# A change to a kernel

A Trainium2 kernel in raw Bass. Each change is traced through the code before it is run; then its result is given, and at the end why.

## The kernel

This version passes the check below. Parts that the changes do not touch are left out, as marked.

~~~python
from contextlib import ExitStack
import concourse.bass as bass
from concourse import mybir
F32, F16, F8, I32 = mybir.dt.float32, mybir.dt.float16, mybir.dt.float8e4, mybir.dt.int32
ACT = mybir.ActivationFunctionType
ALU = mybir.AluOpType
AXX = mybir.AxisListType.X
RMAX = bass.bass_isa.ReduceOp.max
P = 128
N = 1250
NT = -(-N // P)
NP_ = NT * P
D = 1024
KC = D // P
# ... lines 15 to 19 left out
BANK = 512
QUAD = 4
GS = 32
NG = NP_ // GS
GW = NT * GS
# ... lines 25 to 29 left out
X_SCALE = 2.0 ** 10
# ... lines 31 to 41 left out
NB = NG + 1
LO_UNIT = 256
PARTS = [1] * 4 + [2] * 10 + [3] * 5 + [2]
WK, WV, WQ, WO, WN0, WS0, WN1, WS1 = range(8)
NORM_AT = {1: 6 * BANK, 2: 7 * BANK, 3: 2 * BANK, 4: 2 * BANK, 5: 6 * BANK, 6: 6 * BANK}
MEAN_AT = 6 * BANK
DEG_AT = 7 * BANK
M_BANK = {5: 4, 6: 2, 7: 6}
def gps_kernel(nc, x, src_cols, dst_cols, dst_rows, Wself0, Wneigh0, b0, Wself1, Wneigh1, b1,
               Wq, bq_cols, Wk, bk, Wv, bv, Wo, bo, w_all, w1t, w2t, out):
    ctx = ExitStack()
    with ctx:
        def sb(name, shape, dt):
            return ctx.enter_context(nc.sbuf_tensor(name, shape, dt))
        named = {}
        def S(name):
            if name not in named:
                named[name] = ctx.enter_context(nc.semaphore(name))
            return named[name]
        XH = sb("XH", [P, 2, KC, NP_], F16)
        Zb = sb("Zb", [P, 2 * NT * D], F16)
        S0 = sb("S0", [P, 2 * KC * D], F16)
        S1 = sb("S1", [P, 2 * KC * D], F16)
        AT = sb("AT", [P, NT * NP_], F16)
        STREAM = sb("STREAM", [P, 4, D], F32)
        SPLIT = sb("SPLIT", [P, 2, D], F32)
# ... lines 68 to 74 stand in the diff
        iota_s = sb("iota_s", [P, P], F16)
        ones = sb("ones", [P, P], F32)
        key_m = sb("key_m", [P, ECP], F32)
        key_s = sb("key_s", [P, ECP], F32)
        bnd = sb("bnd", [P, NB], I32)
        NPW = sb("NPW", [P, 8, KC], F32)
        MW = sb("MW", [P, 2, HC], F32)
        st = sb("st", [P, 12], F32)
        mv = sb("mv", [P, 2], F32)
        AM = sb("AM", [P, 4], F32)
        widths = dict(
            magic=1, eps=1, first=NG, chunk1=2, chunk_left=2,
            ln_std=1, ln_rstd=1, p=8, s=8, sq0=1, sq1=1, norm_kv0=1, norm_kv1=1, a_kv0=1, a_kv1=1, c_kv0=1, c_kv1=1,
            sq_q=2, norm_q=2, sq5=5, norm5=5, bq=KC, bq2=KC, bqs=KC, a_q=1, c_q=1, kv_sq=1, norm_m=1, a_m=1,
            c_u=1, inv=1, tmp=1,
# ... lines 90 to 96 left out
        cols = sb("cols", [P, n_cols], F32)
        def col(name):
            return cols[:, first_col[name]:first_col[name] + widths[name]]
        def at(name, i):
            return cols[:, bass.ds(i + first_col[name], 1)]
# ... lines 102 to 109 stand in the diff
        raw = S0[:, :].bitcast(F32).rearrange("p (k n) -> p k n", k=KC)
        Wv_tail = Zb[:, 2 * KC * D:2 * KC * D + 4 * D].bitcast(F32).rearrange("p (k n) -> p k n", k=2)
        Wo_raw = S1[:, :].bitcast(F32).rearrange("p (k n) -> p k n", k=KC)
        qT = Zb[:, :].rearrange("p (h k n) -> p h k n", h=2, k=KC)
        Z = Zb[:, :].rearrange("p (h t n) -> p h t n", h=2, t=NT)
        stream16 = STREAM[:, :, :].rearrange("p a n -> p (a n)").bitcast(F16)
        n_hots = RING * QUAD
        hot_m = stream16[:, 0:n_hots * GW].rearrange("p (r n) -> p r n", r=n_hots)
        hot_s = stream16[:, n_hots * GW:n_hots * (GW + P)].rearrange("p (r n) -> p r n", r=n_hots)
        kv = AT[:, 0:8 * D].rearrange("p (r q n) -> p r q n", r=2, q=4)
        b_kv = AT[:, 8 * D:12 * D].bitcast(F32).rearrange("p (a n) -> p a n", a=2)
# ... lines 121 to 128 left out
        b_out = TMP[:, 1, :]
        u_out = HL[:, :, :, :].rearrange("p a b n -> p a (b n)").bitcast(F32)
        x1_in = AT[:, 0:4 * D].bitcast(F32).rearrange("p (r n) -> p r n", r=2)
        y_out = AT[:, 4 * D:8 * D].bitcast(F32).rearrange("p (r n) -> p r n", r=2)
        w1q = S0[:, :].bitcast(F8)[:, 0:KC * HID].rearrange("p (k n) -> p k n", k=KC)
# ... lines 134 to 140 left out
        x2T = XH[:, 0, :, :]
        x2_tile = SPLIT[:, 1, :].bitcast(F16).rearrange("p (r k n) -> p r k n", r=2, k=KC)
# ... lines 143 to 148 left out
        wq_d = [nc.dram_tensor(f"w{w + 1}q_scratch", (P, HC * D // 2), F16, kind="Internal").ap() for w in range(2)]
        def Wv_raw(kc):
            return STREAM[:, kc, :] if kc < 4 else SPLIT[:, kc - 4, :] if kc < 6 else Wv_tail[:, kc - 6, :]
        def wait(eng, name, count):
            if not isinstance(count, int) or count > 0:
                eng.wait_ge(S(name), count)
# ... lines 155 to 158 left out
        def tile_of(t):
            return bass.ds(t * P, P)
        def count_bank(g):
            return 2 + 4 * (g % 2) + (g // 2) % 2
        def parts_of(tile):
            return range(sum(PARTS[:tile]), sum(PARTS[:tile + 1]))
# ... lines 165 to 175 stand in the diff
        w_flat = [w1t.rearrange("r (q n) -> (r q) n", n=D), w2t]
        NPW_all = NPW[:, :, :].rearrange("p w k -> p (w k)")
        def quant_src(w, i, j):
# ... lines 179 to 181 left out
        def steps(eng, a, b, body):
            assert (b - a) % 2 == 0
            with eng.Fori(0, (b - a) // 2) as pair:
                for j in range(2):
                    body(pair * 2 + (a + j), j)
        def pairs(eng, a, b, body):
            with eng.Fori(a // 2, b // 2) as pair:
# ... lines 189 to 193 left out
        def _(sp):
            def load_x(t, slot):
                sp.dma_start(XIN[:, slot, :], rows(x, t)).then_inc(S(f"x_in{slot}"), 16)
            def load_split(dram, kc, slot, idx):
# ... lines 198 to 203 stand in the diff
                    load_x(1, 1)
            sp.dma_start(b_kv[:, 0, :], bk.partition_broadcast(P)).then_inc(S("bk_in"), 16)
            for kc in range(KC):
                sp.dma_start(Wv_raw(kc), Wv[kc * P:(kc + 1) * P, :]).then_inc(S(f"wv_in{kc // 2}"), 16)
            sp.wait_ge(S("ln_xn"), 1)
            load_x(2, 0)
            sp.dma_start(b_kv[:, 1, :], bv.partition_broadcast(P)).then_inc(S("bv_in"), 16)
            sp.dma_start(col("bq"), bq_cols).then_inc(S("bq_in"), 16)
            def kv_loads(t, j, first=False, split=False, more=True):
                if more:
                    sp.wait_ge(S("ln_xn"), t + 1)
                    load_x(t + 2, 1 - j)
                if split:
                    for n in range(2):
                        kc = 2 * (t - 4) + n
                        load_split(Wq, kc, n, KC * WQ + kc)
                for n in range(NORMS + KV_MEANS):
# ... lines 221 to 223 left out
                    wait(sp, "stream_used", (NORMS + KV_MEANS) * (t - 1) + n - 3)
# ... lines 225 to 240 left out
            sp.wait_ge(S("kv_ps"), NT)
# ... lines 242 to 245 left out
            sp.dma_start(TMP[:, 1, :], bo.partition_broadcast(P)).then_inc(S("b_out_in"), 16)
            def mean_loads(w, first, last):
                with sp.Fori(first // 4, last // 4) as i:
                    for j in range(4):
                        mean_load(w, 4 * i + j, j)
            sp.wait_ge(S("ln_xn"), NT)
# ... lines 252 to 255 left out
            for t in range(2):
                load_split(Wneigh0, t, t, 24 + t)
            def late_mean(k):
                sp.wait_ge(S("stream_used"), k + (8 * NORMS + U_FIRST))
                sp.dma_start(TMP[:, 0, :], rows(w_flat[1], k + (U_FIRST - HC))).then_inc(S("mean_in"), 16)
            def u_moves(t, j, split=True, x_too=True):
                late_mean(t)
                if split:
                    load_split(Wneigh0, t, j, 24 + t)
                sp.wait_ge(S("u"), t + 1)
                sp.dma_start(rows(u_d, t), u_out[:, j, :]).then_inc(S(f"u_out{j}"), 16)
                if x_too:
                    load_x(t + 2, j)
# ... lines 269 to 280 stand in the diff
                for n in range(4):
                    c = 32 * w + 4 * t + n
                    sp.wait_ge(S("quantized"), c + 1)
                    sp.dma_start(wq_d[w][:, bass.ds((4 * t + n) * (D // 2), D // 2)],
                                 q8_of[w][0][:, n % 2, :].bitcast(F16))\
# ... lines 286 to 291 left out
            load_split(Wneigh1, 0, 0, 40)
            def h_moves(t, j, more=True):
                if more:
                    load_split(Wneigh1, t + 1, 1 - j, 40 + 1 + t)
                quant_moves(0, t, j, more)
            steps(sp, 0, 6, h_moves)
            h_moves(6, 0)
            h_moves(7, 1, False)
            for t in range(2):
                sp.wait_ge(S(f"u_out{t}"), 16 * NT // 2)
# ... lines 302 to 312 left out
            sp.dma_start(S0[:, :], wq_d[0]).then_inc(S("w1q_in"), 16)
            sp.wait_ge(S("split_lo"), 56)
            def x1_moves(t, j, quant=True, more=True):
# ... lines 316 to 320 left out
                sp.dma_start(rows(x1_d, t), TMP[:, 1, :]).then_inc(S("x1_out"), 16)
# ... lines 322 to 344 left out
        def _(pool):
            nc.gpsimd.memset(ident[:, :], 0.0).then_inc(S("ident0"), 1)
            pool.wait_ge(S("ident0"), 1)
            nc.gpsimd.affine_select(out=ident[:, :], in_=ident[:, :], compare_op=ALU.not_equal, fill=1.0, base=0,
                                    pattern=[[-1, P]], channel_multiplier=1).then_inc(S("ident"), 1)
            nc.gpsimd.memset(zero[:, :], 0.0).then_inc(S("fills"), 1)
            nc.gpsimd.memset(ones[:, :], 1.0).then_inc(S("fills"), 1)
# ... lines 352 to 358 left out
            nc.gpsimd.iota(iota_m[:, :], [[1, GW]], base=0, channel_multiplier=0,
                           allow_small_or_imprecise_dtypes=True).then_inc(S("iotas"), 1)
            nc.gpsimd.iota(iota_s[:, :], [[1, P]], base=0, channel_multiplier=0,
                           allow_small_or_imprecise_dtypes=True).then_inc(S("iotas"), 1)
            nc.gpsimd.memset(one16[:, :], 1.0).then_inc(S("iotas"), 1)
# ... lines 364 to 367 left out
            pool.wait_ge(S("k_ps"), NT)
            nc.gpsimd.memset(qT[:, :, :, N:NP_], 0.0).then_inc(S("pad0"), 1)
            def x2_pool(t, j):
                pool.wait_ge(*x2T_in(t, j))
                wait(pool, "f1_ps", 8 * (t - 1))
                nc.gpsimd.tensor_copy(x2_tile[:, j, :, :], x2T[:, :, tile_of(t)]).then_inc(S("x2_tile"), 1)
# ... lines 374 to 376 left out
            steps(pool, 2, NT, x2_pool)
        @block.scalar
        def _(act):
            A = nc.scalar.activation
            def ln_std(t):
                act.wait_ge(S("ln_mv"), t + 1)
# ... lines 383 to 389 stand in the diff
                for h in range(2):
# ... lines 391 to 398 stand in the diff
                turn_rows(t, j)
            def norm(name, n, count):
                act.wait_ge(S("norm_ps"), count)
                A(col(name), ps[:, NORM_AT[count]:NORM_AT[count] + n], ACT.Sqrt).then_inc(S("norm"), 1)
            def split(dst, src, scale):
                A(dst, src, ACT.Copy, scale=scale).then_inc(S("split_hi"), 1)
            def split_chunk(dst, kc, slot, idx, scale):
                act.wait_ge(S(f"split_in{slot}"), 8 * (idx - KC * WQ - slot) + 16)
                alone(act)
                split(dst[:, kc, 0, :], SPLIT[:, slot, :], scale)
            def square(n, kc):
                if n == 0:
                    act.wait_ge(S(f"wk_in{kc}"), 16)
                else:
                    act.wait_ge(S(f"wv_in{kc // 2}"), 32)
                wait(act, "squared", 8 * n + kc - 3)
                A(kv[:, 1, kc % 4, :], Wv_raw(kc) if n else raw[:, kc, :], ACT.Square,
                  accum_out=NPW[:, n, kc:kc + 1]).then_inc(S("squared"), 1)
            def k_hi(t, j):
                act.wait_ge(S("k_t"), t + 1)
                A(kv[:, j, 0, :], TMP[:, 1, :], ACT.Relu).then_inc(S("k_hi"), 1)
            def v_hi(t, j):
# ... lines 421 to 457 stand in the diff
                        split_chunk(Wq_s, kc, n, KC * WQ + kc, at("s", WQ))
                if norms:
                    for n in range(NORMS + KV_MEANS):
                        if ln and n == 2:
                            ln_std(t + 2)
                        if ln and n == 3:
                            ln_hi(t + 2, j)
                        act.wait_ge(S(f"stream_in{n % 4}"), 32 * (t - 1) + 16 * (n // 4) + 16)
                        alone(act)
                        if n < NORMS:
                            total = NPW_all[:, bass.ds(WQ * KC + NORMS * (t - 1) + n, 1)]
                        else:
                            total = MW_all[:, bass.ds(KV_MEANS * (t - 1) + n - NORMS, 1)]
# ... lines 471 to 477 stand in the diff
            act.wait_ge(S("scales"), 3)
            for t in range(4, 8):
                kv_act(t, t % 2, split_too=True)
            kv_act(8, 0, ln=False)
            def add_up(c, slot, count):
                act.wait_ge(S(f"stream_in{slot}"), count)
                alone(act)
                A(STREAM[:, slot, :], STREAM[:, slot, :], ACT.Abs,
# ... lines 486 to 490 left out
            kv_act(9, 1, ln=False, norms=False)
            def q_hi(m, j):
                act.wait_ge(S("q_t"), m + 1)
                alone(act)
                A(qT[:, 0, m, 0:N], q_t[:, j, 0:N], ACT.Relu).then_inc(S("q_hi"), 1)
# ... lines 496 to 498 left out
            def m_hi(p, bank):
                act.wait_ge(S("m_ps"), p + 1)
                alone(act)
                A(M_s[:, p, 0, :], banks(bank), ACT.Copy, scale=col("a_m")).then_inc(S("m_hi"), 1)
# ... lines 503 to 506 left out
            for m in range(3):
                q_hi(m, m % 2)
                if m == 0:
                    act.wait_ge(S("kvT"), 16)
                    A(banks(6), kvT, ACT.Square, accum_out=col("kv_sq")).then_inc(S("kv_sq"), 1)
# ... lines 512 to 523 left out
            def counts_act(tile):
                for part in parts_of(tile):
# ... lines 526 to 529 left out
                    A(AT[:, (g // 4) * NP_:(g // 4 + 1) * NP_].rearrange("p (s n) -> p s n", s=NT)[
                        :, :, (g % 4) * GS:(g % 4 + 1) * GS],
                      ps[:, count_bank(g) * BANK:count_bank(g) * BANK + GW].rearrange("p (s n) -> p s n", s=NT),
                      ACT.Copy).then_inc(S("at"), 1)
            def late_sum(k):
                act.wait_ge(S("mean_in"), 16 * k + 16)
                A(TMP[:, 0, :], TMP[:, 0, :], ACT.Abs,
                  accum_out=MW_all[:, U_FIRST + k:U_FIRST + k + 1]).then_inc(S("stream_used"), 1)
            for t in range(NT):
                if t > 1:
                    split_chunk(weight(S0), t - 2, t % 2, 24 + t - 2, at("s", WN0))
                counts_act(t)
                late_sum(t)
            def z_act(name, t, bank, scale):
# ... lines 544 to 551 stand in the diff
                    z_act("z0", t - 1, 4 * ((t - 1) % 2), Z0_SCALE)
                if t < KC:
                    split_chunk(weight(S1), t, t % 2, 32 + t, at("s", WS0))
# ... lines 555 to 558 left out
            def h_act(t, j, split_too=True, first=False):
                if split_too:
                    split_chunk(weight(S0), t, j, 40 + t, at("s", WN1))
# ... lines 562 to 564 left out
                A(HL[:, j, 0, :], TMP[:, 1, :], ACT.Relu).then_inc(S("h_hi"), 1)
                wait(act, "h_sq", t)
                act.wait_ge(S("h_hi"), t + 1)
                alone(act)
# ... lines 569 to 574 stand in the diff
                h_act(t, t % 2)
            h_act(8, 0, False)
            h_act(9, 1, False)
            norm("norm_h", 1, 6)
            act.wait_ge(S("f_z1"), 1)
            def z1_act(t, j):
                split_chunk(weight(S1), t, j, 48 + t, at("s", WS1))
                z_act("z1", t, 4 * j, col("f_z1"))
            steps(act, 0, 8, z1_act)
            for t in range(8, NT):
                z_act("z1", t, 4 * (t % 2), col("f_z1"))
            def y_std(t):
                act.wait_ge(S("y_mv"), t + 1)
                A(col("y_std"), mv[:, 1:2], ACT.Sqrt, bias=col("eps")).then_inc(S("y_std"), 1)
            def y_round(t):
                act.wait_ge(S("y_sc"), t + 1)
                A(x2n, x2n, ACT.Identity, bias=col("magic"), scale=col("y_sc")).then_inc(S("r_magic"), 1)
            def x2T_act(t, j):
                act.wait_ge(S("r"), t + 1)
                nc.scalar.dma_start_transpose(x2T[:, :, tile_of(t)], r_rows[:, j, :]).then_inc(S(f"turned{j}"), 16)
# ... lines 595 to 600 left out
            def gelu(t, slot, part=range(8)):
                for n in part:
                    act.wait_ge(S("f1_ps"), 8 * t + n + 1)
                    alone(act)
                    A(hid[:, slot, n * BANK:(n + 1) * BANK], banks(n % 4, 1), ACT.Gelu,
                      scale=at("dq1", t)).then_inc(S("gelu"), 1)
            def hid_round(t, slot):
                act.wait_ge(S("g_sc"), t + 1)
                wait(act, "f2_ps", t - 1)
                for n in range(4):
                    piece = hid[:, slot, n * D:(n + 1) * D]
                    A(piece, piece, ACT.Identity, bias=col("magic"), scale=col("g_sc")).then_inc(S("g_magic"), 1)
# ... lines 613 to 637 left out
        def _(dve):
# ... lines 639 to 655 left out
            def ln_stats(t, j):
                dve.wait_ge(S(f"x_in{j}"), 8 * (t - j) + 16)
                wait(dve, "ln_lo", t)
                for n in range(2):
                    V.bn_stats(st[:, 6 * n:6 * n + 6], XIN[:, j, n * 512:(n + 1) * 512]).then_inc(S("ln_stats"), 1)
                dve.wait_ge(S("ln_stats"), 2 * t + 2)
                alone(dve)
# ... lines 663 to 668 stand in the diff
                                ALU.subtract, ALU.mult).then_inc(S("ln_xn"), 1)
            def ln_lo(t, j):
                dve.wait_ge(S("ln_hi"), t + 1)
# ... lines 672 to 679 stand in the diff
                                       ALU.mult, ALU.subtract).then_inc(S("split_lo"), 1)
            def split_chunk(dst, kc, slot, idx, scale):
                dve.wait_ge(S("split_hi"), idx + 1)
                V.scalar_tensor_tensor(dst[:, kc, 1, :], SPLIT[:, slot, :], scale, dst[:, kc, 0, :],
                                       ALU.mult, ALU.subtract).then_inc(S("split_lo"), 1)
            def weight_scale(n, w):
                dve.wait_ge(S("norm"), n + 1)
                pow2(at("p", w), col("norm_kv" + str(n)))
                link(V.reciprocal(at("s", w), at("p", w)))
                V.tensor_scalar(at("s", w), at("s", w), W_SCALE, None, ALU.mult).then_inc(S("scales"), 1)
                dve.wait_ge(S("scales"), n + 1)
            def bias_max(n):
                dve.wait_ge(S("bk_in" if n == 0 else "bv_in"), 16)
                link(V.tensor_reduce(col("a_kv" + str(n)), b_kv[:, n, :], AXX, ALU.max, apply_absolute_value=True))
            def kv_scale(n, w):
                a, c = col("a_kv" + str(n)), col("c_kv" + str(n))
                link(V.scalar_tensor_tensor(a, at("p", w), 2.0 ** 6, a, ALU.mult, ALU.add))
                range_scale(a, a)
                link(V.tensor_scalar(b_kv[:, n, :], b_kv[:, n, :], a, None, ALU.mult))
                times(c, at("p", w), a, 1.0 / XW)
# ... lines 700 to 717 stand in the diff
                V.tensor_tensor(kv[:, j, 3, :], TMP[:, 1, :], kv[:, j, 2, :],
                                ALU.subtract).then_inc(S("v_lo"), 1)
# ... lines 720 to 726 stand in the diff
            ln_xn(1, 1)
            weight_scale(0, WK)
# ... lines 729 to 755 stand in the diff
                        split_chunk(Wq_s, kc, n, KC * WQ + kc, at("s", WQ))
                if ln:
                    ln_stats(t + 2, j)
                    ln_xn(t + 2, j)
                    ln_lo(t + 2, j)
                v_dve(t, j)
            def other_scales(count, ws, norms):
                dve.wait_ge(S("norm"), count)
                pw, sw = col("p")[:, ws], col("s")[:, ws]
                pow2(pw, norms)
# ... lines 766 to 772 stand in the diff
            dve.wait_ge(S("stream_used"), KC + KV_MEANS)
            V.tensor_reduce(col("sq_q")[:, 0:1], NPW[:, WQ, :], AXX, ALU.add).then_inc(S("sq"), 1)
            kv_dve(3, 1)
            other_scales(3, slice(WQ, WQ + 1), col("norm_q")[:, 0:1])
            link(V.scalar_tensor_tensor(col("a_q"), at("p", WQ), 2.0 ** 6, col("norm_q")[:, 1:2],
                                        ALU.mult, ALU.add))
            range_scale(col("a_q"), col("a_q"))
            times(col("c_q"), at("p", WQ), col("a_q"), 1.0 / XW)
            V.tensor_scalar(col("bqs"), col("bq"), col("a_q"), None, ALU.mult).then_inc(S("c_q"), 1)
            dve.wait_ge(S("c_q"), 1)
            steps(dve, 4, 8, lambda t, j: kv_dve(t, j, split_too=True))
            kv_dve(8, 0, ln=False)
            dve.wait_ge(S("stream_used"), 8 * (NORMS + KV_MEANS))
            V.tensor_reduce(col("sq5"), NPW[:, WO:, :], AXX, ALU.add).then_inc(S("sq"), 1)
            kv_dve(9, 1, ln=False)
            other_scales(4, slice(WO, WS1 + 1), col("norm5"))
            def q_dve(m, j):
                dve.wait_ge(S("q_ps"), m + 1)
                wait(dve, "q_lo", m - 1)
                V.tensor_scalar(q_t[:, j, 0:N], banks(3 * j, cut=N), col("c_q"), at("bqs", m),
                                ALU.mult, ALU.add).then_inc(S("q_t"), 1)
                dve.wait_ge(S("q_hi"), m + 1)
                V.scalar_tensor_tensor(qT[:, 1, m, 0:N], q_t[:, j, 0:N], 0.0, qT[:, 0, m, 0:N],
                                       ALU.max, ALU.subtract).then_inc(S("q_lo"), 1)
            q_dve(0, 0)
            dve.wait_ge(S("kv_ps"), NT)
            dve.wait_ge(S("kvT0"), 1)
            for p in range(KC):
                for h in range(2):
                    r = slice(DH * h, DH * h + DH)
                    c = P * p + DH * h
                    V.tensor_copy(kvT[r, c:c + DH], ps[r, 6 * BANK + c:6 * BANK + c + DH]).then_inc(S("kvT"), 1)
# ... lines 805 to 820 left out
                link(V.tensor_scalar(a, col("first"), blk[:, 2 + g:3 + g], None, ALU.is_le))
                link(V.tensor_scalar(b, col("first"), blk[:, g:g + 1], None, ALU.is_ge))
# ... lines 823 to 836 left out
            both, cut, more = blk[:, 96:96 + NB], blk[:, 144:145], blk[:, 145:146]
# ... lines 838 to 861 left out
            def m_dve(p, bank):
                dve.wait_ge(S("m_hi"), p + 1)
                V.scalar_tensor_tensor(M_s[:, p, 1, :], banks(bank), col("a_m"), M_s[:, p, 0, :],
                                       ALU.mult, ALU.subtract).then_inc(S("m_lo"), 1)
# ... lines 866 to 897 left out
            dve.wait_ge(S("iotas"), 3)
# ... lines 899 to 905 left out
            def u_out_dve(t, j, first=False):
                dve.wait_ge(S("u_ps"), t + 1)
                dve.wait_ge(S(f"x_in{j}"), 80 + 8 * (t - j) + 16)
                if not first:
                    dve.wait_ge(S(f"u_out{j}"), 8 * (t - j))
# ... lines 911 to 913 left out
                V.tensor_tensor(u_out[:, j, :], u_out[:, j, :], b_out, ALU.add).then_inc(S("u"), 1)
# ... lines 915 to 927 left out
            def z_dve(name, t, bank, scale):
                dve.wait_ge(S(name + "_hi"), t + 1)
                V.scalar_tensor_tensor(Z[:, 1, t, :], banks(bank), scale, Z[:, 0, t, :],
                                       ALU.mult, ALU.subtract).then_inc(S(name + "_lo"), 1)
# ... lines 932 to 960 left out
            link(V.scalar_tensor_tensor(a, at("p", WS0), 2.0 ** 6, a, ALU.mult, ALU.add))
            link(V.scalar_tensor_tensor(a, at("p", WN0), 2.0 ** 6, a, ALU.mult, ALU.add))
            range_scale(a, a)
            link(V.tensor_scalar(b0s, b0s, a, None, ALU.mult))
            times(col("c_h"), at("p", WS0), a, 1.0 / XW)
            times(col("tmp"), at("p", WN0), a, 1.0 / (XW * Z0_SCALE))
            times(col("deg_h"), deg, col("tmp"))
            def quantize(w, t, n, first=False):
                q8, above = q8_of[w]
                dve.wait_ge(S(f"stream_in{n}"), stream_base[n] + 128 * w + 16 * t + 16)
                wait(dve, "quantized", 32 * w + 4 * t + n)
# ... lines 972 to 976 left out
                    dve.wait_ge(S(f"q8_out{n % 2}"), 256 * w + 32 * t + 16 * (n // 2))
                alone(dve)
                V.scalar_tensor_tensor(q8[:, n % 2, :], STREAM[:, n, :], col("nthr")[:, w:w + 1], above,
# ... lines 980 to 986 stand in the diff
                wait(dve, "h_lo", t)
# ... lines 988 to 993 stand in the diff
                dve.wait_ge(S("h_t1"), t + 1)
                V.scalar_tensor_tensor(TMP[:, 1, :], banks(2), col("c_h"), TMP[:, 0, :],
                                       ALU.mult, ALU.add).then_inc(S("h_t2"), 1)
                dve.wait_ge(S("h_hi"), t + 1)
                V.scalar_tensor_tensor(HL[:, j, 1, :], TMP[:, 1, :], 0.0, HL[:, j, 0, :],
                                       ALU.max, ALU.subtract).then_inc(S("h_lo"), 1)
            h_dve(0, 0, first=True, bank=4)
            h_dve(1, 1)
            steps(dve, 2, 8, h_dve)
# ... lines 1003 to 1013 left out
            times(col("c_x"), at("p", WS1), col("inv"), 1.0 / W_SCALE)
            times(col("tmp"), at("p", WN1), col("inv"), 1.0 / W_SCALE)
            link(V.reciprocal(col("inv"), f))
            times(col("tmp"), col("tmp"), col("inv"))
            times(col("deg_x"), deg, col("tmp"))
# ... lines 1019 to 1024 left out
            def x1_dve(t, j, quant=True, first=False, early=False, bank=0):
# ... lines 1026 to 1030 left out
                wait(dve, "r", t)
# ... lines 1032 to 1043 left out
                for n in range(2):
                    V.bn_stats(st[:, 6 * n:6 * n + 6], TMP[:, 1, n * 512:(n + 1) * 512]).then_inc(S("y_stats"), 1)
# ... lines 1046 to 1051 left out
                V.tensor_scalar(x2n, TMP[:, 1, :], mv[:, 0:1], col("y_rstd"),
                                ALU.subtract, ALU.mult).then_inc(S("x2n"), 1)
# ... lines 1054 to 1077 left out
            def hid_scale(t, slot):
                wait(dve, "g_sc", t)
                wait(dve, "y", t - 1)
# ... lines 1081 to 1116 left out
            steps(dve, 4, 8, ffn_dve)
# ... lines 1118 to 1121 left out
        def _(pe):
            mm = nc.tensor.matmul
            pe.sem_inc(S("free"), RING)
            def product(acc, left, right, ready=None, halves="split", between={}):
                passes = ((0, 0), (0, 1), (1, 0)) if ready is None else ((0, 0), (1, 0), (0, 1))
                for kc in range(KC):
                    if kc in between:
                        between[kc]()
                    for i, (l, r) in enumerate(passes):
                        if ready is not None and i != 1:
                            pe.wait_ge(S(halves + ("_lo" if r else "_hi")), ready + kc + 1)
                        for n in range(2):
                            last = mm(acc[:, n * BANK:(n + 1) * BANK], left(l, kc),
# ... lines 1135 to 1154 stand in the diff
                return lambda kc, r: w[:, kc, r, :]
            def kv_sum(t, j, first=False, last_rows=P):
                pe.wait_ge(S("k_lo"), t + 1)
                pe.wait_ge(S("v_lo"), t + 1)
                for p in range(KC):
                    c = slice(P * p, P * p + P)
                    for n, (a, b) in enumerate(((2, 0), (2, 1), (3, 0))):
                        last = mm(ps[:, 6 * BANK + P * p:6 * BANK + P * p + P], kv[0:last_rows, j, a, c],
                                  kv[0:last_rows, j, b, c], start=(first and n == 0 and p % 4 == 0),
                                  stop=(last_rows != P and n == 2), skip_group_check=True)
# ... lines 1165 to 1173 stand in the diff
            def v_pe(t, ready=None):
                wait(pe, "v_t", t)
                product(banks(4), of_x(t), of(Wv_s), ready).then_inc(S("v_ps"), 1)
            def kv_pe(t, j):
                k_pe(t, j)
                kv_sum(t - 1, 1 - j)
                v_pe(t)
# ... lines 1181 to 1197 stand in the diff
            k_pe(4, 0)
            kv_sum(3, 1)
            pe.wait_ge(S("norm"), 3)
            v_pe(4)
            kv_pe(5, 1)
            steps(pe, 6, 8, lambda t, j: kv_pe(t, j))
            kv_pe(8, 0)
            k_pe(9, 1)
            kv_sum(8, 0)
            pe.wait_ge(S("sq"), 5)
            total(4, col("sq5"), 5)
            v_pe(9)
            def q_pe(m, j, ready=None):
                wait(pe, "q_t", m - 1)
                mc = bass.ds(m * P, P)
                for kc in range(KC):
                    if ready is not None:
                        pe.wait_ge(S("split_lo"), ready + kc + 1)
                    for l, rs in ((0, (0, 1)), (1, (0,))):
                        for r in rs:
                            for a in range(0, N, BANK):
                                b = min(a + BANK, N)
                                last = mm(ps[:, 3 * j * BANK + a:3 * j * BANK + b], Wq_s[:, kc, l, mc],
                                          XH[:, r, kc, a:b], start=(kc == 0 and l == 0 and r == 0),
                                          stop=(kc == KC - 1 and l == 1))
                last.then_inc(S("q_ps"), 1)
            def m_pe(p, bank):
                for n in range(2):
                    last = mm(ps[:, (bank + n) * BANK:(bank + n + 1) * BANK], kvT[:, p * P:(p + 1) * P],
                              Wo_raw[:, p, n * BANK:(n + 1) * BANK], start=True, stop=True)
                last.then_inc(S("m_ps"), 1)
# ... lines 1229 to 1232 left out
            pe.wait_ge(S("k_t"), NT)
# ... lines 1234 to 1260 left out
            def count_pe(part):
# ... lines 1262 to 1265 left out
                if part != 1:
                    wait(pe, "at", part - 4)
# ... lines 1268 to 1292 left out
            def u_pe(t):
                wait(pe, "u", t - 1)
                product(banks(4 * (t % 2)), lambda l, p: qT[:, l, p, tile_of(t)], of(M_s), 0 if t == 0 else None, "m",
                        counts_between(t, {7: lambda: pe.wait_ge(S("m_lo"), 8)} if t == 0 else {}))\
                    .then_inc(S("u_ps"), 1)
            pe.wait_ge(S("iotas"), 3)
# ... lines 1299 to 1301 left out
            def z0_pe(t):
                wait(pe, "z0_lo", t - 1)
                product(banks(4 * (t % 2)), of_x(t), of(weight(S0)),
                        between=counts_between(NT + t)).then_inc(S("z0_ps"), 1)
# ... lines 1306 to 1311 left out
            def edge_sum(t, name, bank=0):
                for s in range(NT):
                    for r in range(2):
                        for n in range(2):
                            last = mm(banks(bank + n, 1), AT_tile(t, s),
                                      Z[:, r, s, n * BANK:(n + 1) * BANK], start=(s == 0 and r == 0),
                                      stop=(s == NT - 1 and r == 1))
                last.then_inc(S(name), 1)
            def s0_pe(t):
                wait(pe, "h_t2", t)
                product(banks(2), of_x(t), of(weight(S1))).then_inc(S("s0_ps"), 1)
            def h_pe(t, j, first=False):
                if not first:
                    wait(pe, "h_t1", t)
                edge_sum(t, "g0_ps")
                s0_pe(t)
            def deg_pe():
                for t in range(NT):
                    for s in range(NT):
                        last = mm(ps[:, DEG_AT + 2 * t:DEG_AT + 2 * t + 2], AT_tile(t, s), one16[:, :],
                                  start=(t == 0 and s == 0), stop=(s == NT - 1), skip_group_check=True)
                last.then_inc(S("deg_ps"), 1)
            pe.wait_ge(S("split_lo"), 40)
            pe.wait_ge(S("at"), NG)
            s0_pe(0)
            pe.wait_ge(S("sq"), 6)
            mm(ps[:, MEAN_AT:MEAN_AT + 2], ones[:, :], col("w_sum"), start=True, stop=True).then_inc(S("mean_ps"), 1)
# ... lines 1339 to 1344 left out
            def z1_pe(t, j, between={}):
                wait(pe, "z1_lo", t - 1)
                pe.wait_ge(*hT_in(t, j))
                product(banks(4 * j), of_x(t), of(weight(S0)), between=between).then_inc(S("z1_ps"), 1)
# ... lines 1349 to 1357 left out
            def s1_pe(t):
                wait(pe, "x1", t)
                product(banks(2), of_x(t), of(weight(S1))).then_inc(S("s1_ps"), 1)
            def x1_pe(t, j, first=False):
                if not first:
                    wait(pe, "x1_t1", t)
# ... lines 1364 to 1373 left out
            def f1_pe(t, j, between={}):
                pe.wait_ge(S("x2_tile"), t + 1)
                for n in range(8):
                    if n in between:
                        between[n]()
                    if n % 2 == 0:
                        wait(pe, "gelu", 8 * t + n - 2)
                        alone(pe)
                    for kc in range(KC):
                        last = mm(banks(n % 4, 1), x2_tile[:, j, kc, :], w1q[:, kc, n * BANK:(n + 1) * BANK],
                                  start=(kc == 0), stop=(kc == KC - 1))
                    last.then_inc(S("f1_ps"), 1)
            def f2_pe(t, j, n):
# ... lines 1387 to 1389 left out
                for kc in range(8 * n, 8 * n + 8):
                    for h in range(2):
                        last = mm(banks(4 + h, 1), hid_T[:, j, kc, :], w2q[:, kc, h * BANK:(h + 1) * BANK],
                                  start=(kc == 0), stop=(kc == HC - 1))
                return last
            def out_pe(t, j):
                wait(pe, "y", t)
# ... lines 1397 to 1413 left out
def kernel(**inputs):
# ... lines 1415 to 1426 left out
    arrays = dict(
        x=x, src_cols=src.reshape(ECP, P).T, dst_cols=dst.reshape(ECP, P).T, dst_rows=dst_rows,
        Wself0=a["L0_gnn_W_self0"], Wneigh0=a["L0_gnn_W_neigh0"], b0=a["L0_gnn_b0"],
# ... lines 1430 to 1442 left out
~~~

## The check

Each version is built for the chip and then run in the instruction-level simulator with its race detector on. The run must end, and the outputs must be finite and agree with the reference within bounds. A version can fail by a data race, a semaphore race, a deadlock, NaN or inf, wrong values, a read of memory that it has not written, or a refusal by the build. The simulator fills memory that was never written with NaN and refuses most reads of bytes that still belong to an earlier tile.

## Change 1, to the kernel above

~~~diff
--- before.py
+++ after.py
@@ -68,7 +68,7 @@
         XIN = sb("XIN", [P, 2, D], F32)
         TMP = sb("TMP", [P, 2, D], F32)
         HL = sb("HL", [P, 2, 2, D], F16)
-        ident = sb("ident", [P, P], F16)
+        ident = sb("ident", [P, P], F32)
         zero = sb("zero", [P, P], F16)
         one16 = sb("one16", [P, 2], F16)
         iota_m = sb("iota_m", [P, GW], F16)
@@ -102,8 +102,8 @@
         ps = ctx.enter_context(nc.psum_tensor("ps", [P, 8 * BANK], F32))
         def banks(a, n=2, cut=None):
             return ps[:, a * BANK:a * BANK + (cut or n * BANK)]
-        def turned_ps(bank):
-            return ps[:, bank * BANK:(bank + 1) * BANK].bitcast(F16).rearrange("p (k n) -> p k n", n=P)
+        turned_ps = ps[:, 2 * BANK:4 * BANK].rearrange("p (k n) -> p k n", n=P)
+        x0T = TMP[:, 1, :].rearrange("p (k n) -> p k n", n=P)
         def weight(region):
             return region[:, 0:2 * KC * D].rearrange("p (k h n) -> p k h n", k=KC, h=2)
         Wk_s, Wv_s, Wq_s, M_s = weight(Zb), weight(S1), weight(S0), weight(S1)
@@ -165,11 +165,11 @@
         def turned(j, count):
             return S(f"turned{j}"), count
         def xT_in(t, j):
-            return turned(j, 16 * (t - 2 - j) + 32)
+            return turned(j, 16 * (t - 4 + j) + 32)
         def hT_in(t, j):
-            return turned(j, 128 + 16 * (t - j) + 32)
+            return turned(j, 96 + 32 * j + 16 * (t - j) + 32)
         def x2T_in(t, j):
-            return turned(j, 288 + 8 * (t - j) + 16)
+            return turned(j, 256 + 32 * j + 8 * (t - j) + 16)
         def AT_tile(t, s):
             return AT[:, bass.ds(t * NP_ + s * P, P)]
         MW_all = MW[:, :, :].rearrange("p w k -> p (w k)")
@@ -198,6 +198,7 @@
                 sp.wait_ge(S("split_lo"), idx - 1)
                 sp.dma_start(SPLIT[:, slot, :], rows(dram, kc)).then_inc(S(f"split_in{slot}"), 16)
             load_x(0, 0)
+            sp.wait_ge(S("iotas"), 3)
             for kc in range(KC):
                 sp.dma_start(raw[:, kc, :], Wk[kc * P:(kc + 1) * P, :]).then_inc(S(f"wk_in{kc}"), 16)
                 if kc == 5:
@@ -269,12 +270,10 @@
             steps(sp, 0, 2, lambda t, j: u_moves(t, j, split=False))
             steps(sp, 2, 8, u_moves)
             for t in range(8, NT):
+                load_split(Wself0, t - 8, t % 2, 32 + t - 8)
                 u_moves(t, t % 2, False, False)
             late_mean(NT)
             sp.dma_start(XIN[:, 1, :], b0.partition_broadcast(P)).then_inc(S("b0_in"), 16)
-            sp.wait_ge(S("u_ps"), NT)
-            for t in range(2):
-                load_split(Wself0, t, t, 32 + t)
             late_mean(NT + 1)
             steps(sp, 2, 8, lambda t, j: load_split(Wself0, t, j, 32 + t))
             def quant_moves(w, t, j, more=True):
@@ -383,7 +382,7 @@
                 A(col("ln_std"), mv[:, 1:2], ACT.Sqrt, bias=col("eps")).then_inc(S("ln_std"), 1)
             def ln_hi(t, j):
                 act.wait_ge(S("ln_xn"), t + 1)
-                if t > 3:
+                if t > 4:
                     act.wait_ge(*xT_in(t - 2, j))
                 A(HL[:, j, 0, :], TMP[:, 0, :], ACT.Copy, scale=X_SCALE).then_inc(S("ln_hi"), 1)
             def turn_rows(t, j):
@@ -391,8 +390,11 @@
                     nc.scalar.dma_start_transpose(XH[:, h, :, tile_of(t)], HL[:, j, h, :])\
                         .then_inc(S(f"turned{j}"), 16)
             def xT_first(t):
-                act.wait_ge(S("xT_ps"), 2 * t + 1)
-                A(XH[:, 0, :, tile_of(t)], turned_ps(2), ACT.Copy).then_inc(S("xT_hi"), 1)
+                act.wait_ge(S("xT_ps"), t + 1)
+                if t == 0:
+                    A(x0T[:, 0:4, :], turned_ps[:, 0:4, :], ACT.Copy).then_inc(S("x0T"), 1)
+                    act.wait_ge(S("x0T"), 2)
+                A(XH[:, 0, :, tile_of(t)], turned_ps, ACT.Copy, scale=X_SCALE).then_inc(S("ln_hi"), 1)
             def xT_act(t, j):
                 act.wait_ge(S("ln_hi"), t + 1)
                 act.wait_ge(S("ln_lo"), t + 1)
@@ -421,37 +423,39 @@
                 act.wait_ge(S("v_t"), t + 1)
                 A(kv[:, j, 2, :], TMP[:, 1, :], ACT.Copy).then_inc(S("v_hi"), 1)
             act.wait_ge(S("eps"), 1)
+            A(col("tmp"), col("eps"), ACT.Sqrt)
             ln_std(0)
             square(0, 0)
-            ln_hi(0, 0)
-            square(0, 1)
-            square(0, 2)
             xT_first(0)
-            for kc in range(3, KC):
+            for kc in range(1, KC):
                 square(0, kc)
             ln_std(1)
             norm("norm_kv0", 1, 1)
             act.wait_ge(S("scales"), 1)
             for kc in range(KC):
+                if kc == 4:
+                    xT_first(1)
                 split(Wk_s[:, kc, 0, :], raw[:, kc, :], at("s", WK))
-                if kc == 3:
-                    ln_hi(1, 1)
-            xT_first(1)
             for kc in range(KC):
                 square(1, kc)
-            ln_std(2)
-            k_hi(0, 0)
+                if kc == 1:
+                    k_hi(0, 0)
+                if kc == 3:
+                    ln_std(2)
+            xT_first(2)
             norm("norm_kv1", 1, 2)
+            k_hi(1, 1)
             act.wait_ge(S("scales"), 2)
             for kc in range(KC):
                 split(Wv_s[:, kc, 0, :], Wv_raw(kc), at("s", WV))
-                if kc == 1:
-                    ln_hi(2, 0)
             v_hi(0, 0)
-            def kv_act(t, j, ln=True, norms=True, split_too=False):
-                if norms:
+            def kv_act(t, j, ln=True, norms=True, split_too=False, first=False):
+                if norms and not first:
                     xT_act(t + 1, 1 - j)
-                k_hi(t, j)
+                if t == 2:
+                    act.wait_ge(S("kv_ps"), 1)
+                if not first:
+                    k_hi(t, j)
                 if split_too:
                     for n in range(2):
                         kc = 2 * (t - 4) + n
@@ -471,7 +475,7 @@
                         A(STREAM[:, n % 4, :], STREAM[:, n % 4, :], ACT.Square if n < NORMS else ACT.Abs,
                           accum_out=total).then_inc(S("stream_used"), 1)
                 v_hi(t, j)
-            kv_act(1, 1)
+            kv_act(1, 1, first=True)
             kv_act(2, 0)
             kv_act(3, 1)
             norm("norm_q", 2, 3)
@@ -544,8 +548,6 @@
                 act.wait_ge(S(name + "_ps"), t + 1)
                 alone(act)
                 A(Z[:, 0, t, :], banks(bank), ACT.Copy, scale=scale).then_inc(S(name + "_hi"), 1)
-            for j in range(2):
-                act.wait_ge(S(f"u_out{j}"), 16 * NT // 2)
             act.wait_ge(S("u_ps"), NT)
             for t in range(NT):
                 if t > 0:
@@ -569,6 +571,8 @@
                 A(banks(4), HL[:, j, 0, :], ACT.Square, accum_out=at("h_sq", t)).then_inc(S("h_sq"), 1)
                 act.wait_ge(S("h_lo"), t + 1)
                 turn_rows(t, j)
+            for j in range(2):
+                act.wait_ge(S(f"u_out{j}"), 16 * NT // 2)
             h_act(0, 0, first=True)
             h_act(1, 1, first=True)
             for t in range(2, 8):
@@ -663,6 +667,8 @@
                 V.bn_aggr(mv[:, :], st[:, :]).then_inc(S("ln_mv"), 1)
             def ln_xn(t, j):
                 dve.wait_ge(S("ln_std"), t + 1)
+                if isinstance(t, int) and 0 < t < 4:
+                    dve.wait_ge(S("xT_ps"), t)
                 V.reciprocal(col("ln_rstd"), col("ln_std")).then_inc(S("ln_rstd"), 1)
                 dve.wait_ge(S("ln_rstd"), t + 1)
                 V.tensor_scalar(TMP[:, 0, :], XIN[:, j, :], mv[:, 0:1], col("ln_rstd"),
@@ -672,8 +678,12 @@
                 V.scalar_tensor_tensor(HL[:, j, 1, :], TMP[:, 0, :], X_SCALE, HL[:, j, 0, :],
                                        ALU.mult, ALU.subtract).then_inc(S("ln_lo"), 1)
             def xT_first(t):
-                dve.wait_ge(S("xT_ps"), 2 * t + 2)
-                V.tensor_copy(XH[:, 1, :, tile_of(t)], turned_ps(3)).then_inc(S("xT_lo"), 1)
+                dve.wait_ge(S("xT_ps"), t + 1)
+                if t == 0:
+                    V.tensor_copy(x0T[:, 4:8, :], turned_ps[:, 4:8, :]).then_inc(S("x0T"), 1)
+                dve.wait_ge(S("ln_hi"), t + 1)
+                V.scalar_tensor_tensor(XH[:, 1, :, tile_of(t)], turned_ps, X_SCALE, XH[:, 0, :, tile_of(t)],
+                                       ALU.mult, ALU.subtract).then_inc(S("ln_lo"), 1)
             def split(dst, src, scale, idx):
                 dve.wait_ge(S("split_hi"), idx + 1)
                 V.scalar_tensor_tensor(dst[:, 1, :], src, scale, dst[:, 0, :],
@@ -700,18 +710,19 @@
             def square_sum(n, w):
                 dve.wait_ge(S("squared"), 8 * (n + 1))
                 V.tensor_reduce(col("sq" + str(n)), NPW[:, w, :], AXX, ALU.add).then_inc(S("sq"), 1)
-            def k_t(t):
+            def k_t(t, scale="c_kv0", after=True):
                 dve.wait_ge(S("k_ps"), t + 1)
-                wait(dve, "v_lo", t)
-                V.scalar_tensor_tensor(TMP[:, 1, :], banks(0), col("c_kv0"), b_kv[:, 0, :],
+                if after:
+                    wait(dve, "v_lo", t)
+                V.scalar_tensor_tensor(TMP[:, 1, :], banks(0), col(scale), b_kv[:, 0, :],
                                        ALU.mult, ALU.add).then_inc(S("k_t"), 1)
             def k_lo(t, j):
                 dve.wait_ge(S("k_hi"), t + 1)
                 V.scalar_tensor_tensor(kv[:, j, 1, :], TMP[:, 1, :], 0.0, kv[:, j, 0, :],
                                        ALU.max, ALU.subtract).then_inc(S("k_lo"), 1)
-            def v_dve(t, j):
+            def v_dve(t, j, early=0):
                 dve.wait_ge(S("v_ps"), t + 1)
-                dve.wait_ge(S("k_lo"), t + 1)
+                dve.wait_ge(S("k_lo"), t + 1 + early)
                 V.scalar_tensor_tensor(TMP[:, 1, :], banks(4), col("c_kv1"), b_kv[:, 1, :],
                                        ALU.mult, ALU.add).then_inc(S("v_t"), 1)
                 dve.wait_ge(S("v_hi"), t + 1)
@@ -720,7 +731,6 @@
             V.memset(col("eps"), EPS_LN).then_inc(S("eps"), 1)
             ln_stats(0, 0)
             ln_xn(0, 0)
-            ln_lo(0, 0)
             xT_first(0)
             ln_stats(1, 1)
             square_sum(0, WK)
@@ -729,27 +739,28 @@
             for kc in range(KC):
                 split(Wk_s[:, kc, :, :], raw[:, kc, :], at("s", WK), kc)
                 if kc == 3:
-                    ln_lo(1, 1)
+                    xT_first(1)
             bias_max(0)
-            xT_first(1)
             kv_scale(0, WK)
-            k_t(0)
+            k_t(0, "a_kv0", False)
             ln_stats(2, 0)
+            k_lo(0, 0)
+            ln_xn(2, 0)
             bias_max(1)
+            xT_first(2)
             square_sum(1, WV)
-            ln_xn(2, 0)
-            k_lo(0, 0)
+            k_t(1, after=False)
             weight_scale(1, WV)
+            k_lo(1, 1)
             for kc in range(KC):
                 split(Wv_s[:, kc, :, :], Wv_raw(kc), at("s", WV), KC + kc)
                 if kc == 1:
                     kv_scale(1, WV)
-                if kc == 2:
-                    ln_lo(2, 0)
-            v_dve(0, 0)
-            def kv_dve(t, j, ln=True, split_too=False):
-                k_t(t)
-                k_lo(t, j)
+            v_dve(0, 0, early=1)
+            def kv_dve(t, j, ln=True, split_too=False, first=False):
+                if not first:
+                    k_t(t)
+                    k_lo(t, j)
                 if split_too:
                     for n in range(2):
                         kc = 2 * (t - 4) + n
@@ -766,7 +777,8 @@
                 link(V.reciprocal(sw, pw))
                 V.tensor_scalar(sw, sw, W_SCALE, None, ALU.mult).then_inc(S("scales"), 1)
                 dve.wait_ge(S("scales"), count)
-            steps(dve, 1, 3, lambda t, j: kv_dve(t, 1 - j))
+            kv_dve(1, 1, first=True)
+            kv_dve(2, 0)
             dve.wait_ge(S("bq_in"), 16)
             link(V.tensor_tensor(col("bq2"), col("bq"), col("bq"), ALU.mult))
             V.tensor_reduce(col("sq_q")[:, 1:2], col("bq2"), AXX, ALU.add).then_inc(S("sq"), 1)
@@ -980,7 +992,6 @@
                                        ALU.is_lt, ALU.subtract, saturate=False).then_inc(S("quantized"), 1)
             def h_dve(t, j, quant=True, first=False, bank=0):
                 if quant:
-                    split_chunk(weight(S0), t, j, 40 + t, at("s", WN1))
                     for n in range(2):
                         quantize(0, t, n, first)
                 dve.wait_ge(S("g0_ps"), t + 1)
@@ -988,6 +999,7 @@
                 V.scalar_tensor_tensor(TMP[:, 0, :], banks(bank), at("deg_h", t), b0s,
                                        ALU.mult, ALU.add).then_inc(S("h_t1"), 1)
                 if quant:
+                    split_chunk(weight(S0), t, j, 40 + t, at("s", WN1))
                     for n in range(2, 4):
                         quantize(0, t, n)
                 dve.wait_ge(S("s0_ps"), t + 1)
@@ -1135,20 +1147,24 @@
                                       right(kc, r)[:, n * BANK:(n + 1) * BANK],
                                       start=(kc == 0 and i == 0), stop=(kc == KC - 1 and i == 2))
                 return last
-            def turn(bank, pieces, n=8):
-                for k in range(n):
-                    last = nc.tensor.transpose(turned_ps(bank)[:, k, :], pieces(k), ident[:, :])
-                return last
             def total(count, src, n):
                 mm(ps[:, NORM_AT[count]:NORM_AT[count] + n], ones[:, :], src, start=True, stop=True)\
                     .then_inc(S("norm_ps"), 1)
-            def xT_first(t, j):
-                wait(pe, "xT_hi", t)
-                wait(pe, "xT_lo", t)
-                pe.wait_ge(S("ln_hi"), t + 1)
-                turn(2, lambda k: HL[:, j, 0, k * P:(k + 1) * P]).then_inc(S("xT_ps"), 1)
-                pe.wait_ge(S("ln_lo"), t + 1)
-                turn(3, lambda k: HL[:, j, 1, k * P:(k + 1) * P]).then_inc(S("xT_ps"), 1)
+            def xT_first(t):
+                wait(pe, "ln_hi", t)
+                wait(pe, "ln_lo", t)
+                pe.wait_ge(S("ln_xn"), t + 1)
+                for k in range(KC):
+                    last = nc.tensor.transpose(turned_ps[:, k, :], TMP[:, 0, k * P:(k + 1) * P], ident[:, :])
+                last.then_inc(S("xT_ps"), 1)
+            def k_first():
+                pe.wait_ge(S("x0T"), 2)
+                for kc in range(KC):
+                    pe.wait_ge(S(f"wk_in{kc}"), 16)
+                    for n in range(2):
+                        last = mm(banks(n, 1), x0T[:, kc, :], raw[:, kc, n * BANK:(n + 1) * BANK],
+                                  start=(kc == 0), stop=(kc == KC - 1))
+                last.then_inc(S("k_ps"), 1)
             def of_x(t):
                 return lambda l, kc: XH[:, l, kc, tile_of(t)]
             def of(w):
@@ -1165,9 +1181,9 @@
                 last.then_inc(S("kv_ps"), 1)
             def k_pe(t, j, ready=None, between={}):
                 wait(pe, "k_t", t)
-                if isinstance(t, int) and t < 2:
-                    pe.wait_ge(S("xT_hi"), t + 1)
-                    pe.wait_ge(S("xT_lo"), t + 1)
+                if isinstance(t, int) and t < 3:
+                    pe.wait_ge(S("ln_hi"), t + 1)
+                    pe.wait_ge(S("ln_lo"), t + 1)
                 else:
                     pe.wait_ge(*xT_in(t, j))
                 product(banks(0), of_x(t), of(Wk_s), ready, between=between).then_inc(S("k_ps"), 1)
@@ -1181,17 +1197,26 @@
             def Wv_total():
                 pe.wait_ge(S("sq"), 2)
                 total(2, col("sq1"), 1)
+            pe.wait_ge(S("fills"), 2)
+            pe.wait_ge(S("iotas"), 3)
+            with pe.Fori(0, 8):
+                for n in range(4):
+                    mm(banks(7, cut=GW), zero[:, :], iota_m[:, :], start=True, stop=True)
             pe.wait_ge(S("ident"), 1)
-            xT_first(0, 0)
-            pe.wait_ge(S("fills"), 2)
+            xT_first(0)
+            k_first()
             pe.wait_ge(S("sq"), 1)
             total(1, col("sq0"), 1)
-            k_pe(0, 0, ready=0, between={4: lambda: xT_first(1, 1)})
-            k_pe(1, 1, between={3: Wv_total})
+            xT_first(1)
+            k_pe(1, 1, ready=0)
+            xT_first(2)
+            Wv_total()
+            k_pe(2, 0)
             v_pe(0, ready=8)
             v_pe(1)
             kv_sum(0, 0, first=True)
-            kv_pe(2, 0)
+            kv_sum(1, 1)
+            v_pe(2)
             kv_pe(3, 1)
             pe.wait_ge(S("sq"), 4)
             total(3, col("sq_q"), 2)
~~~

### Trace

1. Hunks in order.
   - `ident` becomes F32 (+256 B per partition).
   - `turned_ps` becomes an F32 view of banks 2 and 3; `x0T` is new, over `TMP[:, 1, :]`.
   - `xT_in`, `hT_in`, `x2T_in` get new counts on `turned0/1`.
   - SP waits `iotas` 3 before the Wk loads.
   - Two Wself0 loads move ahead of `u_moves(8)` and `u_moves(9)`; SP's `u_ps` wait goes.
   - ACT: `ln_hi` guard, `xT_first`, a bare Sqrt into `tmp`, a new prologue order, `kv_act(first=True)`, a `kv_ps` wait at t=2.
   - ACT's `u_out` waits move to before `h_act`.
   - DVE: `xT_ps` wait in `ln_xn`, `xT_first`, `k_t`/`v_dve` arguments, prologue order, WN1 split later in `h_dve`.
   - PE: warm-up loop on bank 7, F32 transposes, `k_first`, new order for tiles 0 to 2.

2. Space. Printed large buffers: XH 40960, Zb 40960, S0 and S1 65536, AT 25600, STREAM 16384, SPLIT, XIN, TMP and HL 32768. Sum 222208 B. Known small ones: `ident` 512, `zero` 256, `iota_m` 640, `iota_s` 256, `ones` 512 and a few hundred more. Active SBUF is 229376 B. `ECP`, `n_cols` and possible further buffers are left out, so the exact total cannot be formed; growth is 256 B and about 3 to 4 KiB appears free. The total already exceeds 208 KiB, so the passing build does not reserve all the scratch. A small risk remains.

3. Counts of `turned`. Tiles 3 to 9 now go by DMA, two transposes of 16 each. Slot 1: t=3 gives 16*0+32=32, t=5 gives 64, t=9 gives 128. Slot 0: t=4 gives 32, t=8 gives 96. `hT_in`: t=0 gives 128 = 96+32; t=1 gives 160 = 128+32. Five h tiles per slot add 160, so 256 and 288 before x2; `x2T_in` starts at 272 and 304, one increment of 16 each. All agree.

4. HL reuse. The first `ln_hi` call is `ln_hi(3, 1)`, in `kv_act(1)`. t=4 takes slot 0, untouched before. t=5 waits `xT_in(3,1)` = 32. The guard `t > 4` is right.

5. Tile 0. `last.then_inc(S("xT_ps"), 1)` follows eight F32 transposes of `TMP[:, 0]` with F32 `ident`; dtypes match. k 0..3 fill bank 2 and 4..7 bank 3. ACT reads `turned_ps[:, 0:4, :]` (bank 2) while DVE reads `4:8` (bank 3). Could they collide next? ACT waits `x0T` 2 before reading both banks, and DVE waits `ln_hi` 1 before its read. PE waits `ln_hi` and `ln_lo` before transposing tile 1. PSUM forbids even read with read of one bank by two engines, per the Trainium skill's PSUM page; these waits keep them apart.

6. `TMP[:, 0]`: `ln_xn(1)`, `(2)`, `(3)` wait `xT_ps` 1, 2, 3, so the transposes have read it. `x0T` in `TMP[:, 1]`: `k_t(0)` waits `k_ps` 1, which `k_first` raises last. The raw Wk chunks are guarded by `wk_in{kc}`. Closed.

7. Values. `k_first` gives the unscaled xn·Wk. `times(c, at("p", w), a, 1.0 / XW)` undoes the two scales in c; the unscaled product needs `a` alone, and `k_t(0, "a_kv0", False)` uses it. XH hi is the scaled cast, lo is `turned_ps*X_SCALE - hi`. Correct.

8. Prologue by queues, looking for a cycle.
   - PE: transposes 0, `k_first`, `total(1)` after `sq` 1.
   - ACT: `xT_first(0)`, squares, `ln_std(1)`, norm.
   - DVE: `xT_first(0)`, `ln_stats(1)`, `square_sum(0)`, `ln_xn(1)`, `weight_scale(0)`. `ln_std(1)` needs `ln_mv` 2, already issued from DVE. No cycle.
   - ACT stops at kc=4 for `xT_ps` 2; PE needs only `ln_xn` 2 and tile 0's `ln_hi`/`ln_lo`. DVE stops after its split 3, for which `split_hi` 4 exists.
   - `k_t(0)` needs `k_ps` 1, done. ACT `k_hi(0)` after two squares needs `k_t` 1. DVE `ln_stats(2)` precedes `k_lo(0)`, and ACT `ln_std(2)` follows `k_hi(0)`; `ln_xn(2)` comes after both.
   - PE `k_pe(1)` needs `k_t` 1 and `split_lo` 8, then transposes 2. DVE and ACT `xT_first(2)` wait `xT_ps` 3. Then `square_sum(1)`, `Wv_total`, norm 2. `k_t(1)` needs `k_ps` 2, raised before; `k_pe(2)` needs `k_t` 2, which precedes `weight_scale(1)`.

9. kv slots and `TMP[:, 1]`. `k_t(1)` skips `v_lo`, but `k_lo(0)`, which precedes it on DVE, waited for `k_hi(0)`, and the wait on `ln_rstd` 3 in `ln_xn(2)` covers the read of `k_lo(0)` itself. `v_dve(0, early=1)` waits `k_lo` 2, so `k_hi(1)` has read too. Square scratch is `kv[:, 1]`: `k_lo(1)` comes after `squared` 16. `k_hi(2)` overwrites `kv[:, 0, 0]`; is `kv_sum(0)` done? `act.wait_ge(S("kv_ps"), 1)` closes it. `k_hi(3)` needs `k_ps` 4 from `k_pe(3)`, issued after `kv_sum(1)`; the Trainium skill's TensorE page says matmuls complete in program order. `kv_sum(1)` waits `k_lo` 2, `v_lo` 2. `k_ps` totals 10 and `kv_ps` 10.

10. `kv_act(2)` calls `xT_act(3,1)`, which waits `ln_hi` 4 and `ln_lo` 4; ACT raised the first in `kv_act(1)` and DVE the second in `kv_dve(1)` before `v_dve(1)`. Fine. `total(3)` writes bank 2 after `k_pe(2)` saw `ln_lo` 3.

11. Warm-up: output is 320 columns of bank 7; `zero` and `iota_m` are both F16. `fills` 2 covers `zero`, `iotas` 3 covers `iota_m`. Bank 7 is later started afresh by `total(2)` and `kv_sum`. Pool lines 352 to 358 are left out; were one to wait on compute it would stall, yet nothing printed suggests it. The bare Sqrt writes `tmp`, which DVE writes much later, after ACT's later increments; the ScalarE queue is strict FIFO, per the PSUM page.

12. Wself0 loads. Index 32 waits `split_lo` 31, so chunk 30 of slot 0 is consumed; index 33 waits 32. Cycle? Chunk 30 needs ACT t=8, after `late_sum(7)`, fed by `late_mean(7)` in `u_moves(7)`. Chunk 31 needs `late_sum(8)`, fed in `u_moves(8)`, before the load at t=9. Of SP's work, `u_out_dve(8)` and `(9)` need only loads and stores already issued. No cycle. ACT still waits `u_ps` NT before writing S1 or Z.

13. Moved `u_out` waits guard HL, which `h_act` writes first among printed lines; Z lies in Zb. Lines 555 to 558 are left out. PE's guards for z0 banks never rested on ACT's wait.

14. `h_dve`: SP's `load_split(t+1)` waits for chunk t-1. SP reaches it after `quantized` 4(t-1)+4, which now follows that split on DVE. `split_hi` for chunk t comes from ACT at the head of `h_act(t)`, whose load was issued in `h_moves(t-1)`. PE waits for no `split_lo` above 40 before `g0_ps`. No cycle.

15. No fault stands. The riskiest new access is `k_hi(2)` overwriting slot 0 of kv before `kv_sum(0)` is certain, closed by the `kv_ps` wait; next, shared reads of banks 2 and 3, closed by `x0T` 2 and `ln_hi`. Unprinted lines and the small space margin leave some doubt. The forecast is a pass.

Verdict before the run: it passes the check (chance of passing: 85 in 100).

### Result

The version passed the check. It also gave the right result on a Trainium2 chip.

## Why change 1 passed

A near version failed with a data race:

~~~text
PsumBankConflict: PSUM bank conflict (core 0): Activation READ(ps) and the earlier DVE READ(ps) both use PSUM bank 3, partitions 0-31, and nothing orders them: the earlier instruction is DVE instruction #7 and engine Activation is only synchronized with DVE instructions through #6.
Prior Instruction I-2582 : DVE TensorCopy wait:S[xT_ps]>=1 out=[dt.float32@TMP_set+1536:[[2048, 128], [1, 512]]] in=[dt.float32@ps_set+1536:[[4096, 128], [1, 512]]]  update:S[x0T]++1
Current Instruction I-1282 : ACT Activation out=[dt.float16@XH_set:[[20480, 128], [1280, 8], [1, 128]]] in=[dt.float32@ps_set+1024:[[4096, 128], [1, 1024]], 0, 1024, 0] func=ActivationFunctionType.Copy  update:S[ln_hi]++1
~~~

From that version to this one:

~~~diff
--- before.py
+++ after.py
@@ -394,4 +394,5 @@
                 if t == 0:
                     A(x0T[:, 0:4, :], turned_ps[:, 0:4, :], ACT.Copy).then_inc(S("x0T"), 1)
+                    act.wait_ge(S("x0T"), 2)
                 A(XH[:, 0, :, tile_of(t)], turned_ps, ACT.Copy, scale=X_SCALE).then_inc(S("ln_hi"), 1)
             def xT_act(t, j):
@@ -452,4 +453,6 @@
                 if norms and not first:
                     xT_act(t + 1, 1 - j)
+                if t == 2:
+                    act.wait_ge(S("kv_ps"), 1)
                 if not first:
                     k_hi(t, j)
~~~

The easiest place to break is the double read of `turned_ps` for tile 0. ACT reads `turned_ps[:, 0:4, :]` (bank 2) while DVE reads `turned_ps[:, 4:8, :]` (bank 3). ACT then reads both banks to write `XH`. The added `act.wait_ge(S("x0T"), 2)` makes that second read follow DVE's copy, because `x0T` reaches 2 only after both copies. In the other direction DVE waits `ln_hi` before its own two-bank read, and PE waits `ln_hi` and `ln_lo` before it transposes the next tile.

The near version lacks that wait. Its message names exactly this pair: the DVE TensorCopy at `ps_set+1536` (bank 3), updating `x0T`, and the ACT Activation at `ps_set+1024`, 1024 columns (banks 2 and 3), updating `ln_hi`. The deciding rule, in the message and in the Trainium skill's PSUM page, is that two engines may not use one bank and quadrant at once, read against read included.

The same diff adds `act.wait_ge(S("kv_ps"), 1)` before `k_hi(2, 0)` overwrites slot 0 of `kv`. `k_ps` 3 comes from `k_pe(2, 0)`, issued before `kv_sum(0, 0, first=True)`, so it does not cover that read. The reported message does not show this second hazard; a version lacking only that wait was not run.

The trace in hindsight. Step 5 decided it: it split the eight pieces between banks 2 and 3, asked about the later shared read, and closed it with `x0T` 2 and `ln_hi`. The near run confirms that this wait carries the order. Step 9 closed the `kv` slot with `kv_ps`. The pass settles the doubts of step 2 on space, where "about 3 to 4 KiB appears free" was a guess over unprinted widths, and of step 11 on the left-out Pool lines. Step 13 also leaned on left-out lines. The chip result was right as well.

To carry over. When one PSUM result is drained by two engines in halves and then read whole, check that each whole-range read waits for the other engine's half-read, since reads of one bank by two engines conflict too.
